# A change to a kernel

A Trainium2 kernel in raw Bass. Each change is traced through the code before it is run; then its result is given, and at the end why.

## The inputs

From the reference program:

~~~python
kernel_name = 'mk_flamingo_gated_d2_seqx_r4_70f2af'
~~~

The reference program's inputs, by name, type and shape:

~~~text
x: float32 [4, 512, 256]
ctx_1024: float32 [4, 64, 256]
mask_1x1xSxS2_ik0: int32 [1, 1, 512, 64]
g_xattn: float32 [2]
g_ffn: float32 [2]
L0_xattn_Wq: float32 [256, 256]
L0_xattn_Wk: float32 [256, 256]
L0_xattn_Wv: float32 [256, 256]
L0_xattn_Wo: float32 [256, 256]
L0_ffn_Wr: float32 [256, 8]
L0_ffn_br: float32 [8]
L0_ffn_W1: float32 [8, 256, 1024]
L0_ffn_b1: float32 [8, 1024]
L0_ffn_W2: float32 [8, 1024, 512]
L0_ffn_b2: float32 [8, 512]
L0_ffn_W3: float32 [8, 512, 256]
L0_ffn_b3: float32 [8, 256]
L1_xattn_Wq_w: float32 [256, 256]
L1_xattn_Wq_b: float32 [256]
L1_xattn_Wk_w: float32 [256, 256]
L1_xattn_Wk_b: float32 [256]
L1_xattn_Wv_w: float32 [256, 256]
L1_xattn_Wv_b: float32 [256]
L1_xattn_Wo_w: float32 [256, 256]
L1_xattn_Wo_b: float32 [256]
L1_ffn_gate_w: float32 [2, 256]
L1_ffn_w1: float32 [2, 256, 1024]
L1_ffn_b1: float32 [2, 1024]
L1_ffn_w2: float32 [2, 1024, 256]
L1_ffn_b2: float32 [2, 256]
L1_ffn_sw1: float32 [256, 1024]
L1_ffn_sb1: float32 [1024]
L1_ffn_sw2: float32 [1024, 256]
L1_ffn_sb2: float32 [256]
~~~

## The kernel

This version passes the check below. Parts that the changes do not touch are left out, as marked.

~~~python
import numpy as np
from contextlib import ExitStack
import concourse.bass as bass
from concourse import mybir
F32 = mybir.dt.float32
F32R = mybir.dt.float32r
BF16 = mybir.dt.bfloat16
I32 = mybir.dt.int32
ALU = mybir.AluOpType
ACT = mybir.ActivationFunctionType
AX = mybir.AxisListType
B, S, D = 4, 512, 256
KEYS = 64
HEADS = 16
HD = D // HEADS
P = 128
T = B * S
NT = T // P
TB = S // P
C = D // P
PAIRS = HEADS // 2
HPC = HEADS // C
E0, F1, F2 = 8, 1024, 512
E1, FH = 2, 1024
M1, M2, MH = F1 // P, F2 // P, FH // P
SLOT = 256
HALVES = SLOT // P
SLOTS0 = T // SLOT + E0 - 1
# ... lines 29 to 34 left out
BITS = 4
HIDDEN_BANKS = (2, 3, 6, 7)
# ... lines 37 to 51 left out
    for _ in range(3):
# ... lines 53 to 58 left out
def normalise_on_vector(nc, dve, mv, var, tmp, rstd, shift, step, q):
    count = 7 * q
# ... lines 61 to 89 left out
def sigmoid_attention(nc, k, io):
# ... lines 91 to 93 left out
    LAST = len(NORMS) - 1
# ... lines 95 to 97 left out
    with ctx:
        def sb(name, shape, dt=F32):
            return ctx.enter_context(nc.sbuf_tensor(f"a_{name}", shape, dt))
        def sem(name):
            k["spent"].append(nc.alloc_semaphore(name=f"a_{name}"))
            return k["spent"][-1]
        w_raw, ctx_raw = k["w_raw"], k["ctx_raw"]
# ... lines 105 to 109 left out
        vz = k["vz"]
        head = k["head"]
        ln_st, ln_mv, ln_var, ln_tmp, ln_rstd, ln_shift = head.tiles
        ln_half = sb("ln_half", [P, TB])
        last_tmp, last_step = sb("last_tmp", [P, TB]), sem("last_step")
        xq = sb("xq", [P, TB, D])
# ... lines 116 to 122 left out
        warm = sb("warm", [P, 1])
# ... lines 124 to 129 left out
        wh_ok, wl_ok, kp_done, kT_ok, odd_ok, kzh_ok, kzl_ok = (
            sem(n) for n in ("wh_ok", "wl_ok", "kp_done", "kT_ok", "odd_ok", "kzh_ok", "kzl_ok"))
        vp_done, vz_ok, vz0, kz0 = sem("vp_done"), sem("vz_ok"), sem("vz0"), sem("kz0")
# ... lines 133 to 138 left out
        y_done, y_used, lg_done, lg_ok = (sem(n) for n in ("y_done", "y_used", "lg_done", "lg_ok"))
# ... lines 140 to 150 left out
        ps = k["ps"]
        block = ctx.enter_context(nc.Block(no_gpsimd_drain=True))
        @block.sync
        def _(sp):
# ... lines 155 to 166 left out
            for scratch, done in (("xs0", z0_st), ("ys0", z_st), ("xs1", z_st), ("ys1", z_st)):
                rows = k[scratch].shape[0]
# ... lines 169 to 179 left out
        def _(pool):
# ... lines 181 to 249 left out
        def _(act):
# ... lines 251 to 342 left out
        def _(dve):
# ... lines 344 to 400 left out
            def place(b, bank):
# ... lines 402 to 453 left out
            for b in range(B):
                dve.wait_ge(vp_done, C * (b % C + 1))
                src = ps[:, 6 + b % C, b // C * D:(b // C + 1) * D].rearrange("p (j a d) -> p j a d", a=2, d=HD)
# ... lines 457 to 486 left out
        def _(pe):
# ... lines 488 to 497 left out
                        last = nc.tensor.transpose(ps[:, c, i * P:(i + 1) * P], xq[:, i, c * P:(c + 1) * P], k["ident"][:])
# ... lines 499 to 581 left out
                        last = nc.tensor.transpose(ps[:, 5, c * SLOT + t * P:c * SLOT + (t + 1) * P], ex[:, t, c * P:(c + 1) * P], k["ident"][:])
# ... lines 583 to 639 left out
class EarlySlot:
# ... lines 641 to 645 left out
        def sem(name):
            self.spent.append(nc.alloc_semaphore(name=name))
            return self.spent[-1]
        self.nc, self.ps = nc, k["ps"]
# ... lines 650 to 654 left out
        self.rows, self.h2 = k["xn"][:, HALVES:HALVES + C], k["xn"][:, TB:TB + M2]
        self.w1_ld, self.w2_ld, self.w3_ld, self.b_ld = (sem(n) for n in ("ew1_ld", "ew2_ld", "ew3_ld", "eb_ld"))
        self.done, self.gelu_ok, self.y_done, self.y_st = (sem(n) for n in ("eh_done", "eg_ok", "ey_done", "ey_st"))
# ... lines 658 to 695 left out
    def gelu(self, act, chunks):
        for m in chunks:
# ... lines 698 to 702 left out
            self.nc.scalar.activation(self.hidden(m), self.bank(m), ACT.Gelu, bias=self.be[:, m:m + 1]).then_inc(self.gelu_ok, 1)
class Head:
    AHEAD = 2
    NORMS = 2 * B
    def __init__(self, nc, k, sb, stack):
# ... lines 708 to 714 stand in the diff
        self.upto = sb("rows_upto", [P, self.AHEAD, E0])
# ... lines 716 to 719 left out
    def tiles(self):
        return self.st, self.mv, self.var, self.tmp, self.rstd, self.shift
    def gather(self, pool, b):
        for t in range(b * TB, (b + 1) * TB):
            pool.indirect_dma_start(out=self.k["xn"][:, t, :], out_offset=None, in_=self.k["ys0"],
                                    in_offset=bass.IndirectOffsetOnAxis(ap=self.k["back0"][:, t:t + 1], axis=0)).then_inc(self.yg_ok[b], 16)
# ... lines 726 to 757 left out
def softmax_attention(nc, k, io):
# ... lines 759 to 768 left out
    with ctx:
        def sb(name, shape, dt=F32):
            return ctx.enter_context(nc.sbuf_tensor(f"s_{name}", shape, dt))
        def sem(name):
            return ctx.enter_context(nc.semaphore(f"s_{name}"))
# ... lines 774 to 780 stand in the diff
        bo_hi, bo_lo, ones_r = sb("bo_hi", [P, D], F32R), sb("bo_lo", [P, D], F32R), sb("ones_r", [P, P], F32R)
        rw, rw_hi, rw_lo = sb("rw", [P, C, E1]), sb("rw_hi", [P, C, E1], F32R), sb("rw_lo", [P, C, E1], F32R)
        mask_i, cap = sb("mask_i", [P, TB, KEYS], I32), sb("cap", [P, TB, KEYS])
        sc = sb("sc", [P, 3, HEADS, KEYS])
# ... lines 785 to 798 left out
        y_done, y_used, lg_done, lg_ok = (sem(n) for n in ("y_done", "y_used", "lg_done", "lg_ok"))
        fb_ld, f1_ld, f2_ld = sem("fb_ld"), [sem(f"f1_ld{h}") for h in range(2)], [sem(f"f2_ld{h}") for h in range(2)]
        f1h_ok, f1l_ok, f2h_ok, f2l_ok = (sem(n) for n in ("f1h_ok", "f1l_ok", "f2h_ok", "f2l_ok"))
        u_hb, u_relu, u_hh, u_hl, u_y, u_used = (sem(n) for n in ("u_hb", "u_relu", "u_hh", "u_hl", "u_y", "u_used"))
# ... lines 803 to 808 stand in the diff
        @block.sync
        def _(sp):
            sp.wait_ge(bo0, 1)
            sp.dma_start(bo[0:1, :], io["bo"]).then_inc(c_ld, 16)
# ... lines 813 to 818 stand in the diff
                sp.dma_start(f32(sw1_lo(h)), k["fw"][0, E1, :, h * FH:(h + 1) * FH]).then_inc(f1_ld[h], 16)
# ... lines 820 to 823 left out
        def _(pool):
            nc.gpsimd.memset(bo[:], 0.0).then_inc(bo0, 1)
# ... lines 826 to 832 stand in the diff
            pool.wait_ge(yg_ok[2], 16 * TB)
            head.gather(pool, 3)
            for n in range(NT + 1):
                if n < NT:
                    pool.wait_ge(mx_ok, n + 1)
                    nc.gpsimd.tensor_tensor(sc[:, n % 3], sc[:, n % 3], top[:, n % 2, :, None].to_broadcast([P, HEADS, KEYS]),
                                            ALU.subtract).then_inc(sub_ok, 1)
                if 1 <= n < NT + 1:
                    pool.wait_ge(sum_ok, n)
                    nc.gpsimd.tensor_tensor(sc[:, (n - 1) % 3], sc[:, (n - 1) % 3],
                                            rden[:, (n - 1) % 2, :, None].to_broadcast([P, HEADS, KEYS]), ALU.mult).then_inc(nm_ok, 1)
# ... lines 844 to 852 left out
        def _(act):
# ... lines 854 to 925 left out
        def _(dve):
# ... lines 927 to 983 left out
            def weights_lo(w):
                nc.vector.tensor_tensor(w_lo[:, w], w_raw[:, 2 + w], f32(w_hi[:, w]), ALU.subtract).then_inc(wl_ok, 1)
# ... lines 986 to 991 stand in the diff
            nc.vector.tensor_copy(bo_hi[:], bo[:]).then_inc(cst_ok, 1)
# ... lines 993 to 996 left out
            nc.vector.tensor_copy(ones_r[:].rearrange("p (a n) -> p a n", a=2), cap[:, 0:1, :].to_broadcast([P, 2, KEYS])).then_inc(cst_ok, 1)
            dve.wait_ge(cst_ok, 6)
            nc.vector.tensor_scalar(cap[:], mask_i[:], 0.0, HUGE - MASKED, ALU.not_equal, ALU.mult).then_inc(cap_ok, 1)
            dve.wait_ge(cap_ok, 1)
# ... lines 1001 to 1006 stand in the diff
            head.add_rows(dve, 2)
# ... lines 1008 to 1042 left out
        def _(pe):
            def input_T(b):
                pe.wait_ge(n1_ok, b + 1)
                if b:
                    pe.wait_ge(tl1_ok, b)
                for c in range(C):
                    for i in range(TB):
                        last = nc.tensor.transpose(ps[:, c, i * P:(i + 1) * P], xq[:, i, c * P:(c + 1) * P], k["ident"][:])
                last.then_inc(t1_done, 1)
            def q_proj(b):
                pe.wait_ge(tl1_ok, b + 1)
                pe.wait_ge(wl_ok, WQ + 1)
                if b:
# ... lines 1056 to 1064 left out
            def scores(n):
# ... lines 1066 to 1070 left out
                t = slice(i * P, (i + 1) * P)
                for c in range(C):
                    last = mm3(nc, ps[:, 6 + c, :], qT_hi[:, b % 2, c, t], qT_lo[:, b % 2, c, t],
# ... lines 1074 to 1079 stand in the diff
                for j in range(PAIRS):
                    last = nc.tensor.transpose(ps[:, 4 + j // 4, (j % 4) * P:(j % 4 + 1) * P],
                                               sc[:, n % 3, 2 * j:2 * j + 2, :].rearrange("p h n -> p (h n)"), k["ident"][:])
# ... lines 1083 to 1131 left out
            def second_layer(u):
                pe.wait_ge(f2l_ok, 2)
                for t in range(HALVES):
# ... lines 1135 to 1138 left out
                    r = slice(t * P, (t + 1) * P)
                    for j in range(MH):
                        if t == 0:
                            pe.wait_ge(u_hl, u * MH + j + 1)
                        d = slice(j % 4 * D, (j % 4 + 1) * D)
# ... lines 1144 to 1149 stand in the diff
            scores(0)
            for n in range(TICKS):
# ... lines 1152 to 1195 left out
def routing_steps(nc, k, L, sb, sem):
    E = E1 if L else E0
    lg, pos, meta, xs = (k[f"{n}{L}"] for n in ("lg", "pos", "meta", "xs"))
# ... lines 1199 to 1203 left out
    if L:
        spare = k["lg0"][:].rearrange("p t e -> p (t e)").rearrange("p (n e t) -> p n e t", e=E, t=NT)
        tot, inside, upto = (spare[:, i] for i in range(3))
        place = spare[:, 3].rearrange("p e t -> p (e t)").rearrange("p (t e) -> p t e", e=E)
    else:
        tot, inside, upto = (sb(n, [P, E, NT])[:] for n in ("tot", "inside", "upto"))
        place = sb("place", [P, NT, E])[:]
# ... lines 1211 to 1217 left out
    word = sb("word", [P, E])
    posf = top
    chain_s, consts, oh_ok, pre_ok, pos_ok, scat, meta_ok = (
        sem(n) for n in ("r_chain", "consts", "oh_ok", "pre_ok", "pos_ok", "scat", "meta_ok"))
    if L:
        exp_step = sem("exp_step")
    ps = k["ps"]
# ... lines 1225 to 1292 left out
    def on_pe(pe):
        pe.wait_ge(oh_ok, 1)
        rows = oh_b[:].rearrange("p t e -> p (t e)")
# ... lines 1296 to 1298 left out
def slots_of(nc, eng, meta, e, most):
    word = eng.value_load(meta[0:1, bass.ds(e, 1)], min_val=0, max_val=(((E0 << BITS) + most) << BITS) + most)
# ... lines 1301 to 1305 left out
def experts_phase(nc, k, io):
    BL = M1 + M2
    UNIT_BITS = (E0 * T // P).bit_length() - 1
    ctx = ExitStack()
    with ctx:
        def sb(name, shape, dt=F32):
            return ctx.enter_context(nc.sbuf_tensor(f"e_{name}", shape, dt))
        def sem(name):
            k["early"].spent.append(nc.alloc_semaphore(name=f"e_{name}"))
            return k["early"].spent[-1]
        early = k["early"]
        w1_raw, w2_raw, w3_raw = early.w1, early.w2, early.w3
        head = k["head"]
# ... lines 1319 to 1327 left out
        RING = len(HIDDEN_BANKS)
# ... lines 1329 to 1331 left out
        warm = sb("warm", [P, 2])
        be, be_next = sb("be", [P, BL]), sb("be_next", [P, BL])
        be_ok = sem("be_ok")
        xg = sb("xg", [P, HALVES, D])
# ... lines 1336 to 1341 stand in the diff
        w1h_ok, w1l_ok, w2h_ok, w2l_ok, w3h_ok, w3l_ok = (sem(n) for n in ("w1h_ok", "w1l_ok", "w2h_ok", "w2l_ok", "w3h_ok", "w3l_ok"))
        gt_done, gh_ok, gl_ok, hb_done = (sem(n) for n in ("gt_done", "gh_ok", "gl_ok", "hb_done"))
        gelu_ok, hh_ok, hl_ok, y_done, y_used = (sem(n) for n in ("gelu_ok", "hh_ok", "hl_ok", "y_done", "y_used"))
        ps, meta, xs, ys = k["ps"], k["meta0"], k["xs0"], k["ys0"]
        LAST, UNITS, BLOCKS = B - 1, T // SLOT, T // P
# ... lines 1347 to 1350 left out
        slots, some, ends, seen, ones, word = (sb(n, [P, w]) for n, w in (
            ("r_slots", E0), ("r_some", E0), ("r_ends", E0 + 1), ("r_prior", E0 + 1), ("r_ones", E0), ("r_word", E0)))
        spare, count = sb("r_spare", [P, E0]), sb("r_count", [P, SLOTS0 + 1])
        past, rowf = sb("r_past", [P, SLOTS0 + 1, E0]), sb("r_rowf", [P, SLOTS0 + 1])
        rows = sb("r_rows", [1, SLOTS0 + 1], I32)
        skip, visit, visit_ok = sb("r_skip", [P, SLOTS0 + 1, E0]), sb("r_visit", [1, SLOTS0 + 1], I32), sem("visit_ok")
        rest, full, origin = sb("r_rest", [P, E0]), sb("r_full", [P, E0]), sb("r_start", [P, 2])
        counted, early_at, early_ok = sb("r_counted", [P, SLOTS0 + 1]), sb("r_early", [1, 1], I32), sem("early_ok")
        bounds, posy = sb("r_bounds", [P, E0]), sb("r_posy", [P, NT])
# ... lines 1360 to 1370 stand in the diff
        xu = sb("xu", [P, D])
        yu, hu, w1u = sb("yu", [P, D]), sb("hu", [P, BL, P]), sb("w1u", [P, M1, C, P])
        b3u, one = sb("b3u", [1, D]), sb("one", [1, P])
        u1_ld, u2_ld, u3_ld, ux_ld, ub3_ld = sem("u1_ld"), [sem(f"u2_ld{a}") for a in range(2)], sem("u3_ld"), sem("ux_ld"), sem("ub3_ld")
        ub1_ld, ub2_ld = sem("ub1_ld"), sem("ub2_ld")
# ... lines 1376 to 1392 stand in the diff
        UNIT_BANK = 1
        WORDS = (2 * SLOTS0 + 2 << UNIT_BITS) - 1
        def unit_word(eng, u):
            word = eng.value_load(words[0:1, bass.ds(u, 1)], min_val=0, max_val=WORDS)
            why = "the table is built with these bounds"
            block = nc.s_assert_within(eng.snap(word & ((1 << UNIT_BITS) - 1)), 0, E0 * BLOCKS - 1, skip_runtime_bounds_check_because=why)
            place = nc.s_assert_within(eng.snap(word >> UNIT_BITS), 0, 2 * SLOTS0 + 1, skip_runtime_bounds_check_because=why)
            return block, place
# ... lines 1401 to 1406 left out
        def _(sp):
            sp.wait_ge(meta_ok, 4)
            sp.wait_ge(early.done, M1)
            with sp.Fori(0, E0) as e:
                n0, n1, v = slots_of(nc, sp, meta, e, SLOTS0)
                with sp.If(n0 < n1):
# ... lines 1413 to 1418 left out
                    for h in range(2):
                        sp.wait_ge(w2l_ok, v * M2 + (h + 1) * M2 // 2)
                        cols = slice(h * M2 // 2, (h + 1) * M2 // 2)
                        sp.dma_start(w2_raw[:, cols], io["W2"][bass.ds(e * P, P), cols]).then_inc(w2_ld[h], 16)
                    sp.wait_ge(w3l_ok, v + 1)
                    sp.wait_ge(early.y_done, HALVES)
                    sp.dma_start(w3_raw[:], io["W3"][bass.ds(e * P, P)]).then_inc(w3_ld, 16)
# ... lines 1426 to 1429 left out
            sp.dma_start(be_next[:, M1:BL], io["b12"][:, M1:BL]).then_inc(b_ld, 16)
            for which in range(2):
                for f in range(E1 + 1):
                    if which and f == 0:
                        sp.wait_ge(w2l_ok, visits * M2 + M2)
                    if which and f == 1:
# ... lines 1436 to 1442 stand in the diff
            sp.dma_start(xu[:], xs[bass.ds(block * P, P), :]).then_inc(ux_ld, 16)
            units = unit_count(sp)
            with sp.Fori(0, units) as u:
                e = unit_expert(sp, u)
                ahead, _ = unit_word(sp, u + 1)
                sp.wait_ge(uhb_done, u * BL + M1)
# ... lines 1449 to 1454 stand in the diff
                    sp.dma_start(w2_raw[:, cols], io["W2"][bass.ds(e * P, P), cols]).then_inc(u2_ld[a], 16)
# ... lines 1456 to 1464 stand in the diff
            def bucket_of(s):
                block = pool.value_load(rows[0:1, bass.ds(s, 1)], min_val=0, max_val=E0 * UNITS)
                return xs[bass.ds(block * SLOT, SLOT), :].rearrange("(t p) d -> p t d", p=P)
            def result_in_front_of(s):
                place = pool.value_load(result_at[0:1, bass.ds(s, 1)], min_val=0, max_val=2 * SLOTS0 + 1)
                return ys[bass.ds(place * P, SLOT), :].rearrange("(t p) d -> p t d", p=P)
            def slot(s, e=None):
                pool.wait_ge(gt_done, s + 1)
                pool.dma_start(xg[:], bucket_of(s + 1)).then_inc(xg_ld, 16)
                pool.wait_ge(y_used, HALVES * s + HALVES)
                if e is not None:
                    pool.dma_start(b3e[:], io["b3"][:, bass.ds(e * D, D)]).then_inc(b3_ld, 16)
                pool.dma_start(result_in_front_of(s), yo).then_inc(y_st, 16)
            for j in range(BLOCKS):
                nc.gpsimd.memset(step[:, j:j + 1], float(j * P)).then_inc(consts, 1)
            nc.gpsimd.memset(ones[:], 1.0).then_inc(consts, 1)
            nc.gpsimd.memset(ends[:, 0:1], 0.0).then_inc(consts, 1)
            nc.gpsimd.memset(seen[:, 0:1], 0.0).then_inc(consts, 1)
            nc.gpsimd.memset(first[:, 0:1], 0.0).then_inc(consts, 1)
# ... lines 1484 to 1489 stand in the diff
            for j in range(SLOTS0 + 1):
                nc.gpsimd.memset(count[:, j:j + 1], float(j)).then_inc(consts, 1)
            pool.wait_ge(r_pos_ok, 1)
            for t in range(LAST * TB, NT):
                pool.indirect_dma_start(out=xs, out_offset=bass.IndirectOffsetOnAxis(ap=k["pos0"][:, t:t + 1], axis=0),
                                        in_=k["xn"][:, t, :], in_offset=None).then_inc(k["scat0"], 16)
            nc.clear_and_free_semaphores(k["spent"])
            nc.gpsimd.memset(warm[:], 0.0).then_inc(zero_ok, 1)
            e = pool.value_load(early.star[0:1, 0:1], min_val=0, max_val=E0 - 1)
            pool.dma_start(b3e[:], io["b3"][:, bass.ds(e * D, D)]).then_inc(b3_ld, 16)
            pool.wait_ge(rows_ok, 1)
# ... lines 1501 to 1503 left out
            nc.gpsimd.memset(yo, 0.0).then_inc(zero_ok, 1)
# ... lines 1505 to 1512 stand in the diff
                with pool.If(n0 < n1):
# ... lines 1514 to 1519 left out
            pool.wait_ge(y_used, HALVES * n1 + HALVES)
            pool.dma_start(result_in_front_of(n1), yo).then_inc(y_st, 16)
            pool.wait_ge(early_ok, 1)
            place = pool.value_load(early_at[0:1, 0:1], min_val=HALVES, max_val=2 * SLOTS0)
            pool.wait_ge(y_used, HALVES)
            pool.dma_start(ys[bass.ds(place * P, SLOT), :].rearrange("(t p) d -> p t d", p=P), early.y).then_inc(early.y_st, 16)
            pool.wait_ge(gate_ok, 1)
            pool.wait_ge(need_ok, 1)
            needs = [pool.value_load(meta[0:1, E0 + 3 + b:E0 + 4 + b], min_val=0, max_val=E0) for b in range(Head.AHEAD)]
# ... lines 1529 to 1535 stand in the diff
        @block.scalar
        def _(act):
            def slot(s, v=None):
                for m in range(BL):
                    act.wait_ge(hb_done, s * BL + m + 2)
                    act.wait_ge(hl_ok, s * BL + m + 1)
                    nc.scalar.activation(h32[:, m % RING], ps[:, HIDDEN_BANKS[m % RING], 0:SLOT], ACT.Gelu,
                                         bias=be[:, m:m + 1]).then_inc(gelu_ok, 1)
                    if v is not None and m in W2_AT:
# ... lines 1545 to 1547 left out
                        nc.scalar.activation(w2_hi[:, i], w2_raw[:, i], ACT.Copy).then_inc(w2h_ok, 1)
                    if v is not None and m == W3_AT:
                        act.wait_ge(w3_ld, 16 * v + 16)
                        act.wait_ge(y_done, (s + 1) * HALVES + 1)
                        nc.scalar.activation(w3_hi[:], w3_raw[:], ACT.Copy).then_inc(w3h_ok, 1)
                    if m == M1 - 1:
                        transposed(s + 1)
            def transposed(s):
                act.wait_ge(gt_done, s + 1)
# ... lines 1557 to 1563 stand in the diff
                    w = slice(h * Q1, (h + 1) * Q1)
                    nc.scalar.activation(w1_hi[:, w], w1_raw[:, w], ACT.Copy).then_inc(w1h_ok, 1)
            early.gelu(act, range(early.SPLIT, BL))
# ... lines 1567 to 1580 left out
                    first_weights(v + 1)
                act.end_ifs()
# ... lines 1583 to 1594 stand in the diff
                    if m == M1:
                        act.wait_ge(ub2_ld, 16 * u + 16)
                    act.wait_ge(uhb_done, u * BL + BL + m + 1)
                    nc.scalar.activation(hu[:, m], ps[:, HIDDEN_BANKS[m % RING], 0:P], ACT.Gelu,
# ... lines 1599 to 1609 stand in the diff
                dve.wait_ge(gh_ok, s + 1)
                nc.vector.tensor_tensor(gT_lo[:], ps[:, 0, :].rearrange("p (c n) -> p c n", c=C), f32(gT_hi[:]),
                                        ALU.subtract).then_inc(gl_ok, 1)
            def finish(s, loads):
                dve.wait_ge(b3_ld, 16 * loads)
                dve.wait_ge(y_st, 16 * s)
                for t in range(HALVES):
                    dve.wait_ge(y_done, HALVES * s + t + 2)
                    nc.vector.tensor_tensor(yo[:, t], ps[:, 4 + t, 0:D], b3e[:], ALU.add).then_inc(y_used, 1)
            def slot(s, v, first):
                for m in range(BL):
                    n = s * BL + m
                    dve.wait_ge(gelu_ok, n + 1 + RING)
                    nc.vector.tensor_copy(h_hi[:, m], h32[:, m % RING]).then_inc(hh_ok, 1)
                    dve.wait_ge(hh_ok, n + 1)
                    nc.vector.tensor_tensor(h_lo[:, m], h32[:, m % RING], f32(h_hi[:, m]), ALU.subtract).then_inc(hl_ok, 1)
# ... lines 1626 to 1677 left out
            nc.vector.tensor_copy(rows[:], rowf[0:1, :]).then_inc(rows_ok, 1)
# ... lines 1679 to 1681 left out
            nc.vector.tensor_scalar(result_at[:, 1:SLOTS0 + 2], rowf[0:1, :], float(HALVES), None, ALU.add).then_inc(rows_ok, 1)
# ... lines 1683 to 1687 left out
            link(nc.vector.tensor_scalar(word_u[:], count[:, 0:E0], float(BLOCKS), float(HALVES << UNIT_BITS), ALU.mult, ALU.add))
            link(nc.vector.scalar_tensor_tensor(out=word_u[:], in0=full[:], scalar=float(HALVES + (HALVES << UNIT_BITS)), in1=word_u[:],
                                                op0=ALU.mult, op1=ALU.add))
            link(nc.vector.scalar_tensor_tensor(out=word_u[:], in0=first[:, 0:E0], scalar=float(1 << UNIT_BITS), in1=word_u[:],
                                                op0=ALU.mult, op1=ALU.add))
# ... lines 1693 to 1702 stand in the diff
                                         bounds[:, None, :].to_broadcast([P, NT, E0]), ALU.is_ge))
            link(nc.vector.tensor_tensor(after[:], after[:], spare[:, None, :].to_broadcast([P, NT, E0]), ALU.mult))
# ... lines 1705 to 1707 left out
            nc.vector.tensor_copy(k["back0"][:], posy[:]).then_inc(rows_ok, 1)
# ... lines 1709 to 1731 left out
            with dve.Fori(0, E0) as e:
                n0, n1, v = slots_of(nc, dve, meta, e, SLOTS0)
                with dve.If(n0 < n1):
# ... lines 1735 to 1740 left out
                    dve.wait_ge(gelu_ok, n1 * BL + RING)
# ... lines 1742 to 1744 left out
            link(nc.vector.tensor_tensor(need[:], head.upto[:], early.gap[:, None, :].to_broadcast([P, Head.AHEAD, E0]), ALU.add))
            link(nc.vector.tensor_scalar(spare[:], slots[:], float(SLOT), None, ALU.mult))
            link(nc.vector.tensor_tensor(need[:], need[:], spare[:, None, :].to_broadcast([P, Head.AHEAD, E0]), ALU.is_gt))
            link(nc.vector.tensor_scalar(want[:], upto[:, 0:E0], 1.0, None, ALU.add))
# ... lines 1749 to 1755 stand in the diff
                                               ps[:, UNIT_BANK, m * B * KEYS:(m + 1) * B * KEYS].rearrange("p (b n) -> p b n", b=B),
                                               bk[:, m:m + 1], None, ALU.add)
            last.then_inc(kT_ok, 1)
            dve.wait_ge(kT_ok, 1)
# ... lines 1760 to 1772 stand in the diff
                    nc.vector.tensor_scalar(of_head(whole, h), by_head(f32(part)), k["head_rows"][:, h:h + 1], None, ALU.mult)
            head.add_rows(dve, 0)
            head.sums(dve, 0, 0)
            head.norm_chain(dve, 0)
            head.first_norm(dve)
            head.add_rows(dve, 1)
# ... lines 1779 to 1781 left out
        def _(pe):
# ... lines 1783 to 1789 left out
            def slot(s, v):
# ... lines 1791 to 1799 left out
                for m in range(M2):
# ... lines 1801 to 1808 left out
                    pe.wait_ge(w2l_ok, (v + 1) * M2 + m + 1)
# ... lines 1810 to 1816 left out
                pe.wait_ge(y_used, HALVES * s + 2)
                for j in range(M2):
                    pe.wait_ge(hl_ok, s * BL + M1 + j + 1 + RING)
                    for t in range(HALVES):
                        r = slice(t * P, (t + 1) * P)
                        last = mm3(nc, ps[:, 4 + t, 0:D], h_hi[:, M1 + j, r], h_lo[:, M1 + j, r], w3_hi[:, j], w3_lo[:, j], j == 0, j == M2 - 1)
                        if j == M2 - 1:
# ... lines 1824 to 1830 stand in the diff
            ranked, below, ones = ps[:, 1, 0:TB * E0].rearrange("p (t e) -> p t e", e=E0), k["below"][:], k["ones_b"][:]
# ... lines 1832 to 1835 left out
            for m in range(M2):
# ... lines 1837 to 1841 left out
            total = pe.value_load(meta[0:1, E0 + 1:E0 + 2], min_val=1, max_val=SLOTS0)
            with pe.Fori(0, total) as s:
                v = pe.value_load(visit[0:1, bass.ds(s, 1)], min_val=0, max_val=E0 - 1)
                slot(s, v)
            def transpose_unit(u):
                pe.wait_ge(ux_ld, 16 * u + 16)
                for c in range(C):
                    last = nc.tensor.transpose(ps[:, 0, c * P:(c + 1) * P], xu[:, c * P:(c + 1) * P], k["ident"][:])
# ... lines 1850 to 1868 stand in the diff
                pe.wait_ge(u1_ld, 16 * u + 16)
                for m in range(M1):
                    pe.wait_ge(ugelu_ok, u * BL + m + 1)
                    for c in range(C):
                        last = nc.tensor.matmul(ps[:, HIDDEN_BANKS[m % RING], 0:P], w1u[:, m, c], guT[:, c], start=c == 0, stop=c == C - 1)
                    last.then_inc(uhb_done, 1)
                transpose_unit(u + 1)
                for m in range(M2):
                    if m % (M2 // 2) == 0:
                        pe.wait_ge(u2_ld[m // (M2 // 2)], 16 * u + 16)
                    pe.wait_ge(ugelu_ok, u * BL + M1 + m + 1)
                    for j in range(M1):
                        if m == 0:
                            pe.wait_ge(ugelu_ok, u * BL + j + 1 + RING)
                        last = nc.tensor.matmul(ps[:, HIDDEN_BANKS[m % RING], 0:P], w2_raw[:, m, j], hu[:, j], start=j == 0, stop=j == M1 - 1)
                    last.then_inc(uhb_done, 1)
# ... lines 1885 to 1898 left out
                    last = nc.tensor.transpose(ps[:, c, i * P:(i + 1) * P], head.xq[:, i, c * P:(c + 1) * P], k["ident"][:])
            last.then_inc(head.t1_done, 1)
def last_ffn_phase(nc, k, io, out):
    FF = E1 + 1
    UNITS = T // SLOT
    PB = UNITS // B
    ctx = ExitStack()
    with ctx:
        def sb(name, shape, dt=F32):
            return ctx.enter_context(nc.sbuf_tensor(f"f_{name}", shape, dt))
        def sem(name):
            return ctx.enter_context(nc.semaphore(f"f_{name}"))
# ... lines 1911 to 1935 left out
        RING = len(HIDDEN_BANKS)
        h32 = k["vz"][:].rearrange("p b j d -> p b (j d)")
        h_hi, h_lo = sb("h_hi", [P, MH, SLOT], F32R), sb("h_lo", [P, MH, SLOT], F32R)
        chain_s = sem("chain")
        b_ld, wh_ok, wl_ok, xg_ld, y_st, got, x_ok, o_st = (
# ... lines 1941 to 1944 left out
        relu_ok, hh_ok, hl_ok, y_done, y_used = (sem(n) for n in ("relu_ok", "hh_ok", "hl_ok", "y_done", "y_used"))
        ps, meta, xs, ys = k["ps"], k["meta1"], k["xs1"], k["ys1"]
# ... lines 1947 to 1953 left out
        def _(sp):
# ... lines 1955 to 1965 left out
        def _(pool):
# ... lines 1967 to 1975 left out
            for e in range(E1):
                n0, n1, _ = slots_of(nc, pool, meta, e, SLOTS1)
# ... lines 1978 to 1992 left out
        def _(act):
# ... lines 1994 to 2013 left out
            for e in range(E1):
                n0, n1, _ = slots_of(nc, act, meta, e, SLOTS1)
# ... lines 2016 to 2023 left out
        def _(dve):
# ... lines 2025 to 2077 left out
            for e in range(E1):
                n0, n1, _ = slots_of(nc, dve, meta, e, SLOTS1)
# ... lines 2080 to 2102 left out
        def _(pe):
# ... lines 2104 to 2143 left out
            for e in range(E1):
                n0, n1, _ = slots_of(nc, pe, meta, e, SLOTS1)
# ... lines 2146 to 2152 left out
def build(nc, io, out):
    ctx = ExitStack()
    with ctx:
        def sb(name, shape, dt=F32):
            return ctx.enter_context(nc.sbuf_tensor(name, shape, dt))
        k = {
            "ps": ctx.enter_context(nc.psum_tensor("psum", [P, 8, 512], F32)),
            "x": sb("x_res", [P, NT, D]),
            "xn": sb("x_norm", [P, NT, D]),
            "ident": sb("ident", [P, P]),
# ... lines 2163 to 2165 left out
            "w_raw": sb("w_raw", [P, 4, C, D]), "ctx_raw": sb("ctx_raw", [P, C, B, KEYS]),
# ... lines 2167 to 2172 left out
        table = k["lg1"][:].rearrange("p t e -> p (t e)")
# ... lines 2174 to 2176 left out
        k["scat0"], k["y0_st"], k["yu_st"] = (ctx.enter_context(nc.semaphore(n)) for n in ("scat0", "y0_st", "yu_st"))
        k["wa_ld"], k["ctx_ld"] = (ctx.enter_context(nc.semaphore(n)) for n in ("wa_ld", "ctx_ld"))
        k["fw"] = nc.dram_tensor("fw", (2, E1 + 1, P, 2 * FH), F32, kind="Internal").ap()
        for n, rows in (("xs0", E0 * T + SLOT), ("ys0", (SLOTS0 + 2) * SLOT), ("xs1", (SLOTS1 + 1) * SLOT), ("ys1", (SLOTS1 + 1) * SLOT)):
            k[n] = nc.dram_tensor(n, (rows, D), F32, kind="Internal").ap()
        k["vz"] = sb("vz", [P, B, PAIRS, 2 * HD])
# ... lines 2183 to 2185 left out
        with ExitStack() as outer:
            def osb(name, shape, dt=F32):
                return outer.enter_context(nc.sbuf_tensor(name, shape, dt))
            k["zeros"] = osb("zeros", [P, 1024 // P * D])
            k["early"] = EarlySlot(nc, k, osb)
            with ExitStack() as inner:
                def isb(name, shape, dt=F32):
                    return inner.enter_context(nc.sbuf_tensor(name, shape, dt))
# ... lines 2194 to 2205 left out
def kernel(**inputs):
# ... lines 2207 to 2243 left out
    rows = "(b t p) d -> b p t d"
    io = dict(ap)
# ... lines 2246 to 2248 left out
        io[n] = ap[n].to_broadcast([P, ap[n].shape[1]])
    build(nc, io, out.rearrange(rows, b=B, p=P))
    r = run_bass_kernel_spmd(nc, [{f"in_{n}": v for n, v in arrays.items()}], core_ids=[0])
    return r.results[0]["out_0"].reshape(B, S, D)
~~~

## The check

Each version is built for the chip and then run in the instruction-level simulator with its race detector on. The run must end, and the outputs must be finite and agree with the reference within bounds. A version can fail by a data race, a semaphore race, a deadlock, NaN or inf, wrong values, a read of memory that it has not written, or a refusal by the build. The simulator fills memory that was never written with NaN and refuses most reads of bytes that still belong to an earlier tile.

## Change 1, to the kernel above

~~~diff
--- before.py
+++ after.py
@@ -708,7 +708,7 @@
         def sem(name):
             return stack.enter_context(nc.semaphore(f"h_{name}"))
         self.nc, self.k = nc, k
-        self.xq = k["w_raw"][:, 0:2].rearrange("p w c d -> p (w c) d")
+        self.xq = None
         self.st, self.mv = sb("ln_st", [P, TB, 6]), sb("ln_mv", [P, self.NORMS, TB, 2])
         self.var, self.tmp = (sb(n, [P, TB]) for n in ("ln_var", "ln_tmp"))
         self.rstd, self.shift = (sb(n, [P, self.NORMS, TB]) for n in ("ln_rstd", "ln_shift"))
@@ -774,7 +774,7 @@
         kz_hi, kz_lo, vz, w_raw = k["kz_hi"], k["kz_lo"], k["vz"], k["w_raw"]
         w_hi, w_lo = sb("w_hi", [P, 2, C, D], F32R), sb("w_lo", [P, 2, C, D], F32R)
         head = k["head"]
-        ln_rstd, ln_shift, xq = head.rstd, head.shift, head.xq
+        ln_rstd, ln_shift, xq = head.rstd, head.shift, sb("xq", [P, TB, D])
         qT_hi, qT_lo = sb("qT_hi", [P, 2, C, S], F32R), sb("qT_lo", [P, 2, C, S], F32R)
         oT_hi, oT_lo = sb("oT_hi", [P, C, S], F32R), sb("oT_lo", [P, C, S], F32R)
         bq, bo = sb("bq", [P, C]), sb("bo", [P, D])
@@ -803,6 +803,10 @@
         WQ, WO = range(2)
         ps = k["ps"]
         gate, gate_ok = sb("gate", [P, 2]), sem("gate_ok")
+        bv, v_ld, twice_ok, vp_done, vz_ok = sb("bv", [P, D]), sem("v_ld"), sem("twice_ok"), sem("vp_done"), sem("vz_ok")
+        twice = sc[:, 2].rearrange("p h n -> p (h n)").rearrange("p (c b t n) -> p c b t n", c=C, b=B, t=2)
+        def value_rows(b):
+            return ps[:, 4 + b % 2, b // 2 * D:(b // 2 + 1) * D]
         CLD = 16 * 3
         sw1_hi, sw1_lo, sw2_hi, sw2_lo = k["sw1_hi"], k["sw1_lo"], k["sw2_hi"], k["sw2_lo"]
         block = ctx.enter_context(nc.Block(no_gpsimd_drain=True))
@@ -813,6 +817,7 @@
             sp.dma_start(mask_i[:], io["mask"]).then_inc(c_ld, 16)
             sp.dma_start(rw[:], io["rw"][1]).then_inc(c_ld, 16)
             sp.dma_start(bq[:], io["bq"]).then_inc(fb_ld, 16)
+            sp.dma_start(bv[:], io["bv"]).then_inc(v_ld, 16)
             sp.dma_start(k["fb1"][:], io["fb1"]).then_inc(fb_ld, 16)
             sp.wait_ge(xa_ok, 1)
             for h in range(2):
@@ -826,7 +831,7 @@
             nc.gpsimd.memset(gate[:], 0.0).then_inc(gate_ok, 1)
             pool.wait_ge(gate_ok, 1)
             units = pool.value_load(k["meta0"][0:1, E0 + 2:E0 + 3], min_val=1, max_val=E0)
-            pool.wait_ge(k["yu_st"], units * 16 + 16)
+            pool.wait_ge(k["yu_st"], units * 16 + 32)
             nc.gpsimd.tensor_tensor(gate[:, 1:2], gate[:, 0:1], gate[:, 0:1], ALU.add).then_inc(gate_ok, 1)
             pool.wait_ge(gate_ok, 2)
             head.gather(pool, 2)
@@ -986,6 +991,8 @@
             nc.vector.tensor_copy(w_hi[:, WQ], w_raw[:, 2 + WQ]).then_inc(wq_ok, 1)
             dve.wait_ge(wq_ok, 1)
             weights_lo(WQ)
+            nc.vector.tensor_copy(twice.rearrange("p c b t n -> p (c b) t n"), k["ctx_raw"][:].rearrange("p c b n -> p (c b) n")[:, :, None, :]
+                                  .to_broadcast([P, C * B, 2, KEYS])).then_inc(twice_ok, 1)
             transposed_lo(0, th1_ok, tl1_ok)
             dve.wait_ge(c_ld, CLD)
             nc.vector.tensor_copy(rw_hi[:], rw[:]).then_inc(cst_ok, 1)
@@ -1001,6 +1008,15 @@
             nc.vector.tensor_scalar(cap[:], cap[:], MASKED, None, ALU.add).then_inc(cap_ok, 1)
             dve.wait_ge(wh_ok, 1)
             weights_lo(WO)
+            dve.wait_ge(v_ld, 16)
+            dve.wait_ge(vp_done, B)
+            for b in range(B):
+                src = value_rows(b).rearrange("p (j a d) -> p j a d", a=2, d=HD)
+                for a in range(2):
+                    r = slice(a * KEYS, (a + 1) * KEYS)
+                    last = nc.vector.tensor_tensor(k["vz"][r, b, :, a * HD:(a + 1) * HD], src[r, :, a, :],
+                                                   bv[r, :].rearrange("p (j a d) -> p j a d", a=2, d=HD)[:, :, a, :], ALU.add)
+            last.then_inc(vz_ok, 1)
             dve.wait_ge(fb_ld, 32)
             q_lo(0)
             transposed_lo(1, th1_ok, tl1_ok)
@@ -1074,6 +1090,8 @@
                                kz_hi[:, b, c, :], kz_lo[:, b, c, :], True, True)
                 last.then_inc(s_done, 1)
             def probs_T(n):
+                if n == 0:
+                    pe.wait_ge(vz_ok, 1)
                 pe.wait_ge(nm_ok, n + 1)
                 if n:
                     pe.wait_ge(pc_ok, n)
@@ -1144,6 +1162,12 @@
                         last = mm3(nc, ps[:, 4 + t, 0:D], uh_hi[:, j, r], uh_lo[:, j, r],
                                    sw2_hi(j // 4)[:, d], sw2_lo(j // 4)[:, d], j == 0, j == MH - 1)
                     last.then_inc(u_y, 1)
+            pe.wait_ge(twice_ok, 1)
+            for b in range(B):
+                for c in range(C):
+                    last = nc.tensor.matmul(value_rows(b), twice[:, c, b].rearrange("p t n -> p (t n)"),
+                                            w_raw[:, 1, c, :], start=c == 0, stop=c == C - 1)
+                last.then_inc(vp_done, 1)
             q_proj(0)
             input_T(1)
             pe.wait_ge(cst_ok, 6)
@@ -1336,6 +1360,7 @@
         gT_hi, gT_lo = sb("gT_hi", [P, C, SLOT], F32R), sb("gT_lo", [P, C, SLOT], F32R)
         h32 = sb("h32", [P, RING, SLOT])
         h_hi, h_lo = sb("h_hi", [P, BL, SLOT], F32R), sb("h_lo", [P, BL, SLOT], F32R)
+        head.xq = h32[:]
         yo = k["xn"][:, 0:HALVES]
         b_ld, w1_ld, w3_ld, xg_ld = (sem(n) for n in ("b_ld", "w1_ld", "w3_ld", "xg_ld"))
         y_st = k["y0_st"]
@@ -1360,11 +1385,12 @@
         after, gone = sb("r_after", [P, NT, E0]), sb("r_gone", [P, NT])
         consts, r_link, r_oh_ok, r_ranked, r_pos_ok, meta_ok, rows_ok = (
             sem(n) for n in ("consts", "r_link", "r_oh_ok", "r_ranked", "r_pos_ok", "meta_ok", "rows_ok"))
-        CONSTS = BLOCKS + SLOTS0 + 1 + E0 + 8
+        CONSTS = BLOCKS + SLOTS0 + 1 + E0 + 9
         blocks, half, first, upto, word_u = (sb(n, [P, w]) for n, w in (
             ("r_blocks", E0), ("r_half", E0), ("r_first", E0 + 1), ("r_upto", E0 + 1), ("r_wordu", E0)))
         mine, theirs, wordf = sb("r_mine", [P, E0 + 2, E0]), sb("r_theirs", [P, E0 + 2, E0]), sb("r_wordf", [P, E0 + 2])
-        words, whose = (sb(n, [1, E0 + 2], I32) for n in ("r_words", "r_whose"))
+        shifted, whose = sb("r_words", [1, E0 + 3], I32), sb("r_whose", [1, E0 + 2], I32)
+        words = shifted[:, 1:]
         result_at = sb("r_result", [1, SLOTS0 + 2], I32)
         beu1, beu2 = sb("beu1", [P, M1]), sb("beu2", [P, M2])
         guT = sb("guT", [P, C, P])
@@ -1376,17 +1402,14 @@
         ut_done, ug_ok, uhb_done, ugelu_ok, uy_done, uy_used = (
             sem(n) for n in ("ut_done", "ug_ok", "uhb_done", "ugelu_ok", "uy_done", "uy_used"))
         kz_hi, kz_lo = k["kz_hi"], k["kz_lo"]
-        bk, bv = sb("bk", [P, C]), sb("bv", [P, D])
-        twice, twice_ok = hu[:, 0:M1].rearrange("p m n -> p (m n)").rearrange("p (c b t n) -> p c b t n", c=C, b=B, t=2), sem("twice_ok")
+        bk = sb("bk", [P, C])
         kT = xg[:].rearrange("p t d -> p (t d)")
         kT_hi, kT_lo = (t[:].rearrange("p c n -> p (c n)") for t in (gT_hi, gT_lo))
         need, want, needed = sb("r_need", [P, Head.AHEAD, E0]), sb("r_want", [P, E0]), sb("r_needed", [P, Head.AHEAD])
         gate, gate_ok, need_ok = sb("gate", [P, 2]), sem("gate_ok"), sem("need_ok")
-        kb_ld, kp_done, vp_done, kT_ok, kTh_ok, kTl_ok = (sem(n) for n in ("kb_ld", "kp_done", "vp_done", "kT_ok", "kTh_ok", "kTl_ok"))
+        kb_ld, kp_done, kT_ok, kTh_ok, kTl_ok = (sem(n) for n in ("kb_ld", "kp_done", "kT_ok", "kTh_ok", "kTl_ok"))
         def of_head(t, h):
             return t[:, :, :, h * KEYS:(h + 1) * KEYS].rearrange("p b c n -> p (b c) n")
-        def value_rows(b):
-            return ps[:, 4 + b % 2, b // 2 * D:(b // 2 + 1) * D]
         def by_head(t):
             return t.rearrange("p (m n) -> p m n", n=KEYS)
         yu_st = k["yu_st"]
@@ -1436,7 +1459,6 @@
                         sp.wait_ge(w3l_ok, visits + 1)
                     sp.dma_start(k["fw"][which, f], io["fw"][which, f]).then_inc(fw_st, 16)
             sp.dma_start(bk[:], io["bk"]).then_inc(kb_ld, 16)
-            sp.dma_start(bv[:], io["bv"]).then_inc(kb_ld, 16)
             sp.wait_ge(k["scat0"], 16 * NT)
             sp.wait_ge(rows_ok, 4)
             block, _ = unit_word(sp, 0)
@@ -1449,6 +1471,7 @@
                 sp.dma_start(w1u[:], io["W1"][bass.ds(e * P, P)]).then_inc(u1_ld, 16)
                 sp.wait_ge(uhb_done, u * BL + M1 + 1)
                 sp.dma_start(beu1[:], io["b12"][:, bass.ds(e * BL, M1)]).then_inc(ub1_ld, 16)
+                sp.dma_start(xu[:], xs[bass.ds(ahead * P, P), :]).then_inc(ux_ld, 16)
                 for a in range(2):
                     sp.wait_ge(uhb_done, u * BL + M1 + (a + 1) * M2 // 2)
                     cols = slice(a * M2 // 2, (a + 1) * M2 // 2)
@@ -1456,9 +1479,7 @@
                 sp.wait_ge(uy_done, u + 1)
                 sp.dma_start(w3_raw[:], io["W3"][bass.ds(e * P, P)]).then_inc(u3_ld, 16)
                 sp.dma_start(beu2[:], io["b12"][:, bass.ds(e * BL + M1, M2)]).then_inc(ub2_ld, 16)
-                sp.wait_ge(ut_done, u + 1)
                 sp.dma_start(b3u[:], io["b3"][0:1, bass.ds(e * D, D)]).then_inc(ub3_ld, 16)
-                sp.dma_start(xu[:], xs[bass.ds(ahead * P, P), :]).then_inc(ux_ld, 16)
             sp.wait_ge(fw_st, 16 * 2 * (E1 + 1))
         @block.gpsimd
         def _(pool):
@@ -1484,6 +1505,7 @@
             nc.gpsimd.memset(upto[:, 0:1], 0.0).then_inc(consts, 1)
             nc.gpsimd.memset(result_at[:], 0).then_inc(consts, 1)
             nc.gpsimd.memset(meta[:], 0).then_inc(consts, 1)
+            nc.gpsimd.memset(shifted[:, 0:1], 0).then_inc(consts, 1)
             nc.gpsimd.memset(one[:], 1.0).then_inc(consts, 1)
             for e in range(E0):
                 nc.gpsimd.memset(bounds[:, e:e + 1], float((e + 1) * T)).then_inc(consts, 1)
@@ -1505,8 +1527,6 @@
             pool.wait_ge(zero_ok, 2)
             pool.sem_inc(yu_st, 16)
             nc.gpsimd.memset(gate[:], 0.0).then_inc(gate_ok, 1)
-            nc.gpsimd.tensor_copy(twice.rearrange("p c b t n -> p (c b) t n"), k["ctx_raw"][:].rearrange("p c b n -> p (c b) n")[:, :, None, :]
-                                  .to_broadcast([P, C * B, 2, KEYS])).then_inc(twice_ok, 1)
             pool.wait_ge(meta_ok, 4)
             with pool.Fori(0, E0) as e:
                 n0, n1, v = slots_of(nc, pool, meta, e, SLOTS0)
@@ -1529,7 +1549,7 @@
             pool.wait_ge(y_st, n1 * 16 + 16)
             pool.wait_ge(early.y_st, 16)
             for b in range(Head.AHEAD):
-                pool.wait_ge(yu_st, needs[b] * 16 + 16)
+                pool.wait_ge(yu_st, needs[b] * 16 + 32)
                 nc.gpsimd.tensor_tensor(gate[:, 1:2], gate[:, 0:1], gate[:, 0:1], ALU.add).then_inc(gate_ok, 1)
                 pool.wait_ge(gate_ok, b + 2)
                 head.gather(pool, b)
@@ -1557,7 +1577,6 @@
                 nc.scalar.activation(gT_hi[:], ps[:, 0, :].rearrange("p (c n) -> p c n", c=C), ACT.Copy).then_inc(gh_ok, 1)
             act.sem_inc(gelu_ok, RING)
             act.sem_inc(ugelu_ok, RING)
-            act.sem_inc(uy_used, 1)
             def first_weights(v):
                 act.wait_ge(w1_ld, 16 * v + 16)
                 for h in range(1, W1Q):
@@ -1583,12 +1602,21 @@
             def unit_transposed(u):
                 act.wait_ge(ut_done, u + 1)
                 nc.scalar.activation(guT[:], ps[:, 0, 0:C * P].rearrange("p (c n) -> p c n", c=C), ACT.Copy).then_inc(ug_ok, 1)
+            def result_before(u):
+                word = act.value_load(shifted[0:1, bass.ds(u, 1)], min_val=0, max_val=WORDS)
+                place = nc.s_assert_within(act.snap(word >> UNIT_BITS), 0, 2 * SLOTS0 + 1, skip_runtime_bounds_check_because="the table is built with these bounds")
+                act.wait_ge(kT_ok, 1)
+                act.wait_ge(uy_done, u + 1)
+                act.wait_ge(yu_st, 16 * u + 16)
+                nc.scalar.activation(yu[:], ps[:, UNIT_BANK, 0:D], ACT.Copy).then_inc(uy_used, 1)
+                act.wait_ge(uy_used, u + 1)
+                act.dma_start(ys[bass.ds(place * P, P), :], yu[:]).then_inc(yu_st, 16)
             unit_transposed(0)
             act.wait_ge(rows_ok, 4)
+            act.wait_ge(y_st, 16)
             units = unit_count(act)
+            nc.scalar.activation(warm[:, 1:2], warm[:, 0:1], ACT.Gelu)
             with act.Fori(0, units) as u:
-                _, place = unit_word(act, u)
-                nc.scalar.activation(warm[:, 1:2], warm[:, 0:1], ACT.Gelu)
                 for m in range(BL):
                     if m == 0:
                         act.wait_ge(ub1_ld, 16 * u + 16)
@@ -1599,11 +1627,9 @@
                                          bias=beu1[:, m:m + 1] if m < M1 else beu2[:, m - M1:m - M1 + 1]).then_inc(ugelu_ok, 1)
                     if m == M1 - 1:
                         unit_transposed(u + 1)
-                act.wait_ge(uy_done, u + 2)
-                act.wait_ge(yu_st, 16 * u + 16)
-                nc.scalar.activation(yu[:], ps[:, UNIT_BANK, 0:D], ACT.Copy).then_inc(uy_used, 1)
-                act.wait_ge(uy_used, u + 2)
-                act.dma_start(ys[bass.ds(place * P, P), :], yu[:]).then_inc(yu_st, 16)
+                    if m == RING - 1:
+                        result_before(u)
+            result_before(units)
         @block.vector
         def _(dve):
             def transposed(s):
@@ -1693,10 +1719,10 @@
             link(nc.vector.tensor_tensor(mine[:], count[:, 0:E0 + 2, None].to_broadcast([P, E0 + 2, E0]),
                                          upto[:, None, 0:E0].to_broadcast([P, E0 + 2, E0]), ALU.is_equal))
             link(nc.vector.tensor_tensor(mine[:], mine[:], half[:, None, :].to_broadcast([P, E0 + 2, E0]), ALU.mult))
-            for of_e, table in ((word_u[:], words), (count[:, 0:E0], whose)):
+            for of_e, table in ((word_u[:], words), (count[:, 0:E0], whose[:])):
                 link(nc.vector.tensor_tensor(theirs[:], mine[:], of_e[:, None, :].to_broadcast([P, E0 + 2, E0]), ALU.mult))
                 link(nc.vector.tensor_reduce(wordf[:], theirs[:], AX.X, ALU.add))
-                nc.vector.tensor_copy(table[:], wordf[0:1, :]).then_inc(rows_ok, 1)
+                nc.vector.tensor_copy(table, wordf[0:1, :]).then_inc(rows_ok, 1)
             link(nc.vector.tensor_scalar(spare[:], blocks[:], -1.0, float(BLOCKS), ALU.mult, ALU.add))
             link(nc.vector.tensor_copy(posy[:], k["pos0"][:]))
             link(nc.vector.tensor_tensor(after[:], posy[:, :, None].to_broadcast([P, NT, E0]),
@@ -1749,7 +1775,7 @@
             link(nc.vector.tensor_tensor(need[:], need[:], want[:, None, :].to_broadcast([P, Head.AHEAD, E0]), ALU.mult))
             link(nc.vector.tensor_reduce(needed[:], need[:], AX.X, ALU.max))
             nc.vector.tensor_copy(meta[0:1, E0 + 3:E0 + 3 + Head.AHEAD], needed[0:1, :]).then_inc(need_ok, 1)
-            dve.wait_ge(kb_ld, 32)
+            dve.wait_ge(kb_ld, 16)
             dve.wait_ge(kp_done, 1)
             for m in range(C):
                 last = nc.vector.tensor_scalar(kT.rearrange("p (b c n) -> p b c n", b=B, c=C)[:, :, m, :],
@@ -1760,13 +1786,6 @@
             nc.vector.tensor_copy(kT_hi, kT).then_inc(kTh_ok, 1)
             dve.wait_ge(kTh_ok, 1)
             nc.vector.tensor_tensor(kT_lo, kT, f32(kT_hi), ALU.subtract).then_inc(kTl_ok, 1)
-            dve.wait_ge(vp_done, B)
-            for b in range(B):
-                src = value_rows(b).rearrange("p (j a d) -> p j a d", a=2, d=HD)
-                for a in range(2):
-                    r = slice(a * KEYS, (a + 1) * KEYS)
-                    nc.vector.tensor_tensor(k["vz"][r, b, :, a * HD:(a + 1) * HD], src[r, :, a, :],
-                                            bv[r, :].rearrange("p (j a d) -> p j a d", a=2, d=HD)[:, :, a, :], ALU.add)
             dve.wait_ge(kTl_ok, 1)
             for whole, part in ((kz_hi, kT_hi), (kz_lo, kT_lo)):
                 for h in range(HPC):
@@ -1824,7 +1843,7 @@
                             last.then_inc(y_done, 1)
             pe.sem_inc(hb_done, 1)
             pe.sem_inc(y_done, HALVES + 1)
-            pe.sem_inc(uhb_done, BL)
+            pe.sem_inc(uhb_done, M1)
             pe.sem_inc(uy_done, 1)
             early.first_layer(pe, range(early.SPLIT, M1))
             pe.wait_ge(r_oh_ok, 1)
@@ -1850,19 +1869,14 @@
                 last.then_inc(ut_done, 1)
             pe.wait_ge(gl_ok, total + 1)
             transpose_unit(0)
+            pe.wait_ge(ut_done, 1)
+            pe.sem_inc(uhb_done, M2)
             pe.wait_ge(k["wa_ld"], 32)
             for m in range(C):
                 for c in range(C):
                     last = nc.tensor.matmul(ps[:, UNIT_BANK, m * B * KEYS:(m + 1) * B * KEYS], k["w_raw"][:, 0, c, m * P:(m + 1) * P],
                                             k["ctx_raw"][:, c].rearrange("p b n -> p (b n)"), start=c == 0, stop=c == C - 1)
             last.then_inc(kp_done, 1)
-            pe.wait_ge(y_used, HALVES * total + HALVES)
-            pe.wait_ge(twice_ok, 1)
-            for b in range(B):
-                for c in range(C):
-                    last = nc.tensor.matmul(value_rows(b), twice[:, c, b].rearrange("p t n -> p (t n)"),
-                                            k["w_raw"][:, 1, c, :], start=c == 0, stop=c == C - 1)
-                last.then_inc(vp_done, 1)
             units = unit_count(pe)
             with pe.Fori(0, units) as u:
                 pe.wait_ge(ug_ok, u + 1)
~~~

### Trace

1. Hunks in order.
 - Head: `self.xq = None`.
 - Softmax phase: own `xq` [P,4,256]; new `bv`, `v_ld`, `twice_ok`, `vp_done`, `vz_ok`; `twice` over `sc[:, 2]`; `value_rows` in banks 4 and 5; a load of `bv`; gather gate 16n+32.
 - Softmax DVE copies `twice` and writes `vz`; `probs_T(0)` waits on `vz_ok`; PE runs 8 value matmuls before `q_proj(0)`.
 - Experts: `head.xq = h32[:]`; CONSTS +1; `shifted` [1,10+1-0], that is E0+3 = 11 words, with `words = shifted[:, 1:]`; value projection removed from SP, pool, DVE and PE.
 - SP prefetches `xu` earlier; the `ut_done` wait goes.
 - ACT stores each unit result one unit later through `result_before`.
 - PE splits the initial `uhb_done` credit into M1 and M2.

2. `head.xq`: `h32` is [P, RING=4, SLOT=256] and the transposes read `head.xq[:, i, c * P:...]` with i<4, c<2, so the shape fits. Who still uses `h32` when `first_norm` writes it? ACT wrote it only in `slot`; DVE read it in `slot` and has passed `dve.wait_ge(gelu_ok, n1 * BL + RING)`. The unit activations write `hu`, not `h32`. `first_norm` runs on DVE after those reads and after `finish`, whose `y_done` wait covers them: PE increments `y_done` only behind its `hl_ok` waits, and `hl_ok` counts those reads. The old tile overlaid `w_raw[:, 0:2]`; leaving it is what keeps `w_raw[:, 1]` alive for the later phase. The attribute is set before any printed use, near the start of `experts_phase`.

3. Does the softmax phase read freed `h32`? It binds local `xq = sb("xq", ...)`, and `input_T` reads that name. Block 0 was transposed from `head.xq` inside experts, and the printed call there is `input_T(1)`. The writer of local `xq` for later blocks is in lines left out; the name `xq` is local, so the rebinding reaches it.

4. `uhb_done` by number, BL=12, M1=8, M2=4. Start 8; after `transpose_unit(0)` and `pe.wait_ge(ut_done, 1)`, 12. SP at u=0: wait 8 passes and `w1u` loads; wait 9 passes only once the transposes of unit 0 have completed, so overwriting `xu` is ordered. At u=1 wait 12+9=21: unit 0's first layer brings 20, then `transpose_unit(1)`, then the first second-layer group gives 21. The Trainium skill's tensor page states that matmuls start and complete in program order, so 21 implies the read of `xu` is over. Generally u·12+9 follows `transpose_unit(u)`.

5. Could that hang? PE needs `ux_ld` 16(u+2) in `transpose_unit(u+1)`; SP issues that load after u·12+9, reached before PE asks. The `w2_raw` waits of 10 and 12 are met by the second credit. The dropped `ut_done` wait also stood ahead of `b3u`; `sp.wait_ge(uy_done, u + 1)` still covers its reader of unit u-1. ACT waits 12+m+1 = 13 first, above both credits. No cycle.

6. `result_before`, units=2. u=0 after m=3: word `shifted[0]`=0 gives place 0; `kT_ok`≥1; `uy_done`≥1 from the credit; `yu_st`≥16 from pool's `sem_inc`; copy, `uy_used`=1, DMA, `yu_st`=32. u=1: word `shifted[1]`=`words[0]`, `uy_done`≥2, `yu_st`≥32, `uy_used`=2, then 48. After the loop u=2: `words[1]`, then 64. Pool wants needs·16+32: n=2 gives 64, n=1 gives 48. Units' minimum of 1 makes even n=0 reachable.

7. Dummy copy at u=0: bank 1 columns 0:256 hold the K projection, whose two groups fill 512 columns, so they are written. DVE reads the same bank; `act.wait_ge(kT_ok, 1)` comes after that read. The result lands in `ys[0:128]`. Another writer there is `result_in_front_of(0)`, as `result_at[0]` is 0 and later entries have HALVES added. `act.wait_ge(y_st, 16)` orders it: `finish(1)` waits for `y_st` 16 before producing more, so one store is in flight at a time and 16 means that store landed. Unit stores never overlap each other because `yu_st` gates each.

8. Does PE overwrite bank 1 early? The old credit `uy_used`=1 plus one per unit gave u+1 before unit u; now `result_before(u)` gives u+1 inside unit u, at m=3, and totals units+1 as before. The PE wait itself is in lines left out; the counts match the old sequence. PE at unit u's y waits on ACT m=3, which waits only on unit u-1's y and DVE's `kT_ok`, neither needing unit u's y.

9. `shifted`: pool memset of word 0 counts in `consts`, raised from +8 to +9; DVE fills words 1..10, ACT waits `rows_ok` 4. That DVE waits for CONSTS first is in unseen lines, but the constant exists for it. Index u ≤ 8 stays inside 11. `table` now receives APs: `words` is one, `whose[:]` too; [1,10] from `wordf[0:1, :]` matches.

10. Removed waits. DVE's `vp_done` and PE's `y_used`/`twice_ok` served banks 4 and 5 and `hu`; the printed unit code writes banks 0, 1 and HIDDEN_BANKS 2, 3, 6, 7. `kb_ld` falls to 16 with one load left. Before units write HIDDEN_BANKS, `hl_ok` waits in `slot` imply the last gelu reads there ended.

11. Softmax value path. `twice`: 16·64 = 1024 = 2·4·2·64, float32, written by DVE from `ctx_raw`; PE waits `twice_ok`. Groups (b, b+2) share a bank but run one after the other, and disjoint columns mean a later start clears only bits. DVE waits `vp_done` B=4, so no PE write to 4 or 5 from this block remains; the next printed writer, `probs_T(0)`, waits `vz_ok`. `q_proj`'s bank is not printed; printed users occupy 0, 1 (input), 4, 5 (probs), 6, 7 (scores), and 2, 3 remain.

12. Is `sc[:, 2]` overwritten while PE reads `twice`? Tick 2 fills it; DVE's score work follows its `vp_done` wait in program order, since `q_lo(0)` comes after, and scores need that q. So any engine filling it is downstream. Deadlock: PE needs only `twice_ok` first, which DVE gives before waiting on ACT or PE for this path. `vz` reads one PSUM input and one SBUF input per op, as the Trainium skill's PSUM page permits.

13. Space: the softmax phase gains 4 KiB `xq` and 1 KiB `bv` per partition; its total cannot be formed from the printed lines.

14. No printed line leaves a fault. The riskiest access is the early `xu` reload, closed by the M2 credit after `pe.wait_ge(ut_done, 1)` and by in-order matmul completion; next is the dummy store, closed by `act.wait_ge(y_st, 16)`. Space and unseen waits hold the residual doubt. Forecast: the version should pass.

Verdict before the run: it passes the check (chance of passing: 80 in 100).

### Result

The version passed the check.

## Why change 1 passed

A near version failed with a data race:

~~~text
PsumBankConflict: PSUM bank conflict (core 0): DVE READ(psum) and the earlier Activation READ(psum) both use PSUM bank 1, partitions 0-31, and nothing orders them: the earlier instruction is Activation instruction #216 and engine DVE is only synchronized with Activation instructions through #209.
Prior Instruction I-2474 : ACT Activation wait:S[yu_st]>=R[Activation_tmp_2436] out=[dt.float32@e_yu_set:[[256, 128], [1, 256]]] in=[dt.float32@psum_set+512:[[4096, 128], [1, 256]], 0, 1, 0] func=ActivationFunctionType.Copy  update:S[e_uy_used]++1
[cut]
~~~

From that version to this one:

~~~diff
--- before.py
+++ after.py
@@ -709,5 +709,5 @@
             return stack.enter_context(nc.semaphore(f"h_{name}"))
         self.nc, self.k = nc, k
-        self.xq = k["vz"][:].rearrange("p b j d -> p b (j d)")
+        self.xq = None
         self.st, self.mv = sb("ln_st", [P, TB, 6]), sb("ln_mv", [P, self.NORMS, TB, 2])
         self.var, self.tmp = (sb(n, [P, TB]) for n in ("ln_var", "ln_tmp"))
@@ -1064,6 +1064,5 @@
                 for c in range(C):
                     for i in range(TB):
-                        rows = xq if b else head.xq
-                        last = nc.tensor.transpose(ps[:, c, i * P:(i + 1) * P], rows[:, i, c * P:(c + 1) * P], k["ident"][:])
+                        last = nc.tensor.transpose(ps[:, c, i * P:(i + 1) * P], xq[:, i, c * P:(c + 1) * P], k["ident"][:])
                 last.then_inc(t1_done, 1)
             def q_proj(b):
@@ -1362,4 +1361,5 @@
         h32 = sb("h32", [P, RING, SLOT])
         h_hi, h_lo = sb("h_hi", [P, BL, SLOT], F32R), sb("h_lo", [P, BL, SLOT], F32R)
+        head.xq = h32[:]
         yo = k["xn"][:, 0:HALVES]
         b_ld, w1_ld, w3_ld, xg_ld = (sem(n) for n in ("b_ld", "w1_ld", "w3_ld", "xg_ld"))
@@ -1606,4 +1606,5 @@
                 word = act.value_load(shifted[0:1, bass.ds(u, 1)], min_val=0, max_val=WORDS)
                 place = nc.s_assert_within(act.snap(word >> UNIT_BITS), 0, 2 * SLOTS0 + 1, skip_runtime_bounds_check_because="the table is built with these bounds")
+                act.wait_ge(kT_ok, 1)
                 act.wait_ge(uy_done, u + 1)
                 act.wait_ge(yu_st, 16 * u + 16)
~~~

The easiest break was the dummy result at u=0. `result_before(0)` copies `ps[:, UNIT_BANK, 0:D]`, bank 1, on ACT. DVE reads the same bank for the K projection: `kT` gets `ps[:, UNIT_BANK, m * B * KEYS:...]` plus `bk`. The other waits do not order the pair: `uy_done` 1 comes from `pe.sem_inc(uy_done, 1)`, and `yu_st` 16 from `pool.sem_inc(yu_st, 16)`. Only `act.wait_ge(kT_ok, 1)` does, since `last.then_inc(kT_ok, 1)` sits on DVE's last read.

The near version lacks that line. Its message names an ACT Copy into `e_yu_set` from `psum_set+512`, incrementing `e_uy_used`, against a later DVE read of bank 1. The DVE line is cut, so the DVE partner is likely the `kT` `tensor_scalar`. DVE was "only synchronized with Activation instructions through #209", while the copy is #216. The `xq` hunks of that diff change only which tile holds the rows that the transposes read; the transposes write the same PSUM banks, bank 1 among them, in both versions.

The deciding rule is that two engines may not be in one bank and quadrant unordered, two reads included. The message applies it, and the Trainium skill's PSUM page states it, adding that colliding readers mostly get wrong data. The near version on a chip: not run.

The trace in hindsight. Step 7 decided it, closing the bank 1 pair with `act.wait_ge(kT_ok, 1)`; the near version shows that pair failing without the line. Step 8's "waits only on" is too narrow: `result_before` also waits on `yu_st`, as step 6 counts, but that needs no y of unit u, so its conclusion stands. Recounted: 8+4=12 and 12+8+1=21 on `uhb_done`, and 16+16·3=64 on `yu_st` for two units. Step 14 named the `xu` reload and the dummy store as riskiest, not this bank pair.

Steps 3, 8 and 9 rest partly on left-out lines: the writer of the local `xq`, PE's `uy_used` wait and DVE's wait on CONSTS. Step 11 inferred the bank of `q_proj`, and step 13 left the space total open. The pass settles the doubts about the left-out waits for the simulator only.

To carry over. When a software-pipelined store adds a dummy first trip whose semaphores are pre-credited, list every other engine that still touches the PSUM bank it reads, readers included, and find the wait that orders each one.
